# A change to a kernel

A Trainium2 kernel in raw Bass. Each change is traced through the code before it is run; then its result is given, and at the end why.

## The inputs

From the reference program:

~~~python
kernel_name = 'mk_decoder_postln_d2_seqx_r4_89a94b'
~~~

The reference program's inputs, by name, type and shape:

~~~text
x: float32 [8, 256, 512]
ctx_2048: float32 [8, 256, 512]
L0_attn_w_qkv: float32 [1536, 512]
L0_attn_w_out: float32 [512, 512]
L0_xattn_Wq: float32 [512, 512]
L0_xattn_bq: float32 [512]
L0_xattn_Wkv: float32 [512, 1024]
L0_xattn_bkv: float32 [1024]
L0_xattn_Wp: float32 [512, 512]
L0_xattn_bp: float32 [512]
L0_ffn_W0: float32 [2048, 512]
L0_ffn_bias0: float32 [2048]
L0_ffn_W1: float32 [512, 2048]
L0_ffn_bias1: float32 [512]
L1_attn_W_in: float32 [512, 1024]
L1_attn_conv_w: float32 [512, 512, 4]
L1_attn_conv_b: float32 [512]
L1_attn_W_x: float32 [512, 160]
L1_attn_W_dt: float32 [128, 512]
L1_attn_b_dt: float32 [512]
L1_attn_A_log: float32 [512, 16]
L1_attn_D: float32 [512]
L1_attn_W_out: float32 [512, 512]
L1_xattn_Wq: float32 [512, 512]
L1_xattn_Wg: float32 [512, 512]
L1_xattn_bg: float32 [512]
L1_xattn_Wkv: float32 [1024, 512]
L1_xattn_Wo: float32 [512, 512]
L1_ffn_gate: float32 [8, 512]
L1_ffn_expert_bias: float32 [8]
L1_ffn_w1: float32 [8, 256, 512]
L1_ffn_w2: float32 [8, 512, 256]
L1_ffn_w3: float32 [8, 256, 512]
L1_ffn_shared_w1: float32 [256, 512]
L1_ffn_shared_w2: float32 [512, 256]
L1_ffn_shared_w3: float32 [256, 512]
~~~

## The kernel

This version passes the check below. Parts that the changes do not touch are left out, as marked.

~~~python
from contextlib import ExitStack
import concourse.bass as bass
from concourse import mybir
F32 = mybir.dt.float32
F16 = mybir.dt.float16
BF16 = mybir.dt.bfloat16
I16 = mybir.dt.int16
ALU = mybir.AluOpType
ACT = mybir.ActivationFunctionType
AX = mybir.AxisListType
P = 128
B, S, D = 8, 256, 512
T = B * S
TT = T // P
TB = S // P
KD = D // P
H, HD = 16, 32
HQ = P // HD
EPS = 1e-5
SCALE = 1.0 / float(HD) ** 0.5
# ... lines 21 to 23 left out
ONE = 1
class Chain:
    def __init__(self, eng, sem, per=0, turn=0):
        self.eng, self.sem, self.per, self.turn, self.n = eng, sem, per, turn, 0
    def __call__(self, ins):
        self.n += 1
        ins.then_inc(self.sem, 1)
        self.eng.wait_ge(self.sem, ONE + self.turn * self.per + self.n)
    def end(self):
        assert self.n == self.per, (self.n, self.per)
def normalise(v, chain, y, out, ln, n):
    for t in range(TB):
        ins = v.bn_stats(ln.stats[:, t, :], y[:, t, :])
    chain(ins)
    v.sem_inc(ln.stats_seen, 1)
    for t in range(TB):
        ins = v.bn_aggr(ln.moments[:, t, :], ln.stats[:, t, :])
    chain(ins)
    v.tensor_scalar(ln.shifted[:, :], ln.moments[:, :, 1], EPS, None, ALU.add).then_inc(ln.shifted_ready, 1)
    v.wait_ge(ln.rstd_ready, ONE + n + 1)
    for t in range(TB):
        ins = v.tensor_scalar(out[:, t, :], y[:, t, :], ln.moments[:, t, 0:1], ln.rstd[:, t:t + 1],
                              ALU.subtract, ALU.mult)
    return ins
def inverse_root(g, ln, n):
    g.wait_ge(ln.shifted_ready, ONE + n + 1)
    g.tensor_tensor(ln.rstd[:, :], ln.shifted[:, :], ln.minus_half[:, :], ALU.pow).then_inc(ln.rstd_ready, 1)
class Norm:
    def __init__(self, p):
        self.stats = p.sb("stats", [P, TB, 6])
        self.moments = p.sb("moments", [P, TB, 2])
        self.shifted = p.sb("shifted", [P, TB])
        self.rstd = p.sb("rstd", [P, TB])
        self.minus_half = p.sb("minus_half", [P, TB])
        self.stats_seen = p.sem("stats_seen")
        self.half_set = p.sem("half_set")
        self.shifted_ready = p.sem("shifted_ready")
        self.rstd_ready = p.sem("rstd_ready")
def flat(a):
    return a.rearrange("p a b -> p (a b)")
# ... lines 64 to 67 left out
def transpose_tokens(pe, dst, src, ident):
    for t in range(TB):
        for c in range(KD):
            ins = pe.transpose(dst[:, c, t * P:(t + 1) * P], src[:, t, c * P:(c + 1) * P], ident[:, :])
    return ins
def to_features(pe, dst, w, at, xT, tiles=KD):
    for m in range(tiles):
        for c in range(KD):
            ins = pe.matmul(dst[:, m, :], w[:, c, at + m * P:at + (m + 1) * P], xT[:, c, :],
                            start=(c == 0), stop=(c == KD - 1))
    return ins
def to_tokens(pe, dst, xT, w, at=0, width=D, tiles=KD, first=True, last=True):
    for t in range(TB):
        for c in range(tiles):
            ins = pe.matmul(dst[:, t, :], xT[:, c, t * P:(t + 1) * P], w[:, c, at:at + width],
                            start=(first and c == 0), stop=(last and c == tiles - 1))
    return ins
def as_features(wide):
    return wide[:, :, :].rearrange("p t (a s) -> p (t a) s", s=S)
# ... lines 87 to 91 left out
def stream(sp, load, store, first_loaded=False):
# ... lines 93 to 102 left out
class Phase:
# ... lines 104 to 116 left out
        self.nc.all_engine_barrier()
    def __exit__(self, *a):
        return self.stack.__exit__(*a)
    def sb(self, name, shape, dt=F32):
        return self.stack.enter_context(self.nc.sbuf_tensor(f"{self.name}_{name}", shape, dt))
    def ps(self, name, shape, dt=F32):
        return self.stack.enter_context(self.nc.psum_tensor(f"{self.name}_{name}", shape, dt))
    def sem(self, name, start=ONE):
        self.sems.append(self.stack.enter_context(self.nc.semaphore(f"{self.name}_{name}")))
        if start:
            self.nc.gpsimd.sem_inc(self.sems[-1], start)
        return self.sems[-1]
    def block(self):
        self.nc.all_engine_barrier()
        return self.stack.enter_context(self.nc.Block())
def tokens(dram, b):
    return dram.rearrange("(b t p) d -> p b t d", p=P, t=TB)[:, bass.ds(b, 1), :, :].rearrange("p b t d -> p (b t) d")
def tiled(dram):
    return dram.rearrange("(k p) n -> p k n", p=P)
# ... lines 136 to 238 stand in the diff
                            rows = slice(r * HD, (r + 1) * HD)
                            ins = pe.matmul(oT_psum[rows, to * P:(to + 1) * P],
# ... lines 241 to 408 stand in the diff
                          ALU.add))
    chain(v.tensor_reduce(peak[:, :], heads(raw[:, :, :]), AX.X, ALU.max, apply_absolute_value=True))
    chain(v.tensor_scalar(scale[:, :], peak[:, :], factor / 127.0, 1e-8, ALU.mult, ALU.max))
    chain(v.reciprocal(inverse[:, :], scale[:, :]))
    if factor != 1.0:
        chain(v.tensor_scalar(inverse[:, :], inverse[:, :], factor, None, ALU.mult))
    chain(v.tensor_tensor(heads(raw[:, :, :]), heads(raw[:, :, :]),
                          inverse[:, :].rearrange("p (h o) -> p h o", o=1).to_broadcast([P, TB * H, HD]), ALU.mult))
def cross_projections(nc, A, x_in, keep):
    MOVES = 1 + TB * H // 8
    with Phase(nc, "xp") as p:
        w_q = p.sb("w_q", [P, KD, D])
        w_kv = p.sb("w_kv", [P, KD, 2 * D])
        b_q = p.sb("b_q", [P, D])
        b_k = p.sb("b_k", [P, D])
        b_v = p.sb("b_v", [P, KD])
        x = [p.sb(f"x{s}", [P, TB, D]) for s in (0, 1)]
        cT = [p.sb(f"cT{s}", [P, KD, S]) for s in (0, 1)]
        xT = p.sb("xT", [P, KD, S])
        raw = p.sb("raw", [P, TB, D])
        peak = p.sb("peak", [P, TB * H])
        scale = [p.sb(f"scale{i}", [P, TB * H]) for i in (0, 1)]
# ... lines 431 to 433 left out
        kT = p.sb("kT", [3 * HD, H, S], BF16)
# ... lines 435 to 437 left out
        k_split = [p.sb(f"k_split{s}", [P, TB, H, 3, HD], BF16) for s in (0, 1)]
# ... lines 439 to 442 left out
        wide = [p.ps(f"wide{s}", [P, TB, D]) for s in range(3)]
        vt_ps = [p.ps(f"vt_ps{s}", [P, TB, D], BF16) for s in (0, 1)]
        consts = p.sem("consts"); w_loaded = p.sem("w_loaded"); kv_loaded = p.sem("kv_loaded")
        x_loaded = [p.sem(f"x_loaded{s}") for s in (0, 1)]
        c_loaded = [p.sem(f"c_loaded{s}") for s in (0, 1)]
        xT_ps = p.sem("xT_ps"); xT_sb = p.sem("xT_sb")
        q_ps = p.sem("q_ps"); q_raw = p.sem("q_raw")
        k_ps = p.sem("k_ps"); k_raw = p.sem("k_raw")
        v_ps = p.sem("v_ps"); v_sb = p.sem("v_sb")
# ... lines 452 to 458 left out
        def steps(eng, step):
            step(0, 0, False)
            with eng.Fori(0, B // 2 - 1) as pair:
                step(pair * 2 + 1, 1, True)
                step(pair * 2 + 2, 0, True)
            step(B - 1, 1, True)
        @block.sync
        def _(sp):
            sp.dma_start(keep.ident[:, :], A["ident"]).then_inc(consts, 16)
            sp.dma_start(b_v[:, :], A["L0_xattn_bkv"][D:2 * D].rearrange("(k p) -> p k", p=P),
                         allow_slow_non_contiguous=True).then_inc(consts, 16)
            sp.dma_start(b_q[:, :], over_partitions(A["L0_xattn_bq"], D)).then_inc(consts, 16)
            sp.dma_start(b_k[:, :], over_partitions(A["L0_xattn_bkv"][0:D], D)).then_inc(consts, 16)
            sp.dma_start(w_kv[:, :, :], tiled(A["L0_xattn_Wkv"])).then_inc(kv_loaded, 16)
            sp.dma_start(w_q[:, :, :], tiled(A["L0_xattn_Wq"])).then_inc(w_loaded, 16)
            def load(pair, s):
                n = pair * 2 + s
                sp.wait_ge(xT_ps, ONE + pair * 2)
                sp.dma_start(x[s][:, :, :], tokens(x_in, n)).then_inc(x_loaded[s], 16)
                sp.wait_ge(v_ps, ONE + pair * 2)
                sp.dma_start(cT[s][:, :, :], tiled(A["ctxT"])[:, :, bass.ds(n * S, S)]).then_inc(c_loaded[s], 16)
            def keep_q_k(pair, s):
                n = pair * 2 + s
                sp.wait_ge(move_read, ONE + (n + 1) * MOVES)
                sp.sem_inc(sp_waited, 1)
                sp.dma_start(tiled(keep.qT)[:, :, bass.ds(n * S, S)], qT[:, :, :]).then_inc(kept, 16)
                sp.dma_start(keep.kT.rearrange("h r t -> r h t")[:, :, bass.ds(n * S, S)], kT[:, :, :]).then_inc(kept, 16)
# ... lines 486 to 488 left out
        def _(pe):
            pe.wait_ge(consts, ONE + 64)
            def move(n, s):
                for u in range(MOVES):
# ... lines 493 to 495 left out
                    if u == 0:
                        pe.wait_ge(q_int_ready, ONE + n + 1)
                        pe.wait_ge(keep.ident_b_ready, ONE + 1)
                        ins = transpose_tokens(pe, as_features(bank), q_int, keep.ident_b)
                    else:
                        if u == 1:
                            pe.wait_ge(k_split_ready, ONE + n + 1)
                        t, first = (u - 1) // 2, (u - 1) % 2 * 8
# ... lines 504 to 544 left out
            for i in range(TT // TB):
                if i >= 2:
                    pe.wait_ge(vt_read, ONE + i - 1)
                for t in range(TB):
                    for m in range(KD):
                        at = (i * TB + t) * P
# ... lines 551 to 554 left out
        def _(act):
            act.wait_ge(consts, ONE + 64)
            act.activation(keep.ident_b[:, :], keep.ident[:, :], ACT.Copy).then_inc(keep.ident_b_ready, 1)
            def move_out(n, s):
                act.wait_ge(kept, ONE + n * 32)
                for u in range(MOVES):
# ... lines 561 to 564 left out
                    else:
                        t, first = (u - 1) // 2, (u - 1) % 2 * 8
# ... lines 567 to 569 left out
            def step(n, s, has_move):
                act.wait_ge(xT_ps, ONE + n + 1)
                act.wait_ge(q_ps, ONE + n)
                act.activation(flat(xT[:, :, :]), flat(wide[0][:, :, :]), ACT.Copy).then_inc(xT_sb, 1)
                if has_move:
                    move_out(n - 1, 1 - s)
# ... lines 576 to 584 left out
        def _(v):
# ... lines 586 to 614 left out
            end = Chain(v, tail)
# ... lines 616 to 623 left out
        def _(g):
            with g.Fori(0, B // 2) as pair:
                for s in (0, 1):
                    n = pair * 2 + s
                    chain = Chain(g, chain_g, 5, n)
                    part = lambda i: k_split[s][:, :, :, i, :].rearrange("p t h d -> p (t h) d")
# ... lines 630 to 642 left out
SLOTS = 3
RING = 4
LAG = 3
AHEAD = 2
KEYS = T // 2
LOOKS = 3
WHOLE = 2.0 ** 24
def cross_heads(nc, keep):
    with Phase(nc, "xh") as p:
# ... lines 652 to 654 left out
        scale = [p.sb(f"scale{s}", [P, TT]) for s in range(SLOTS)]
        minus = [p.sb(f"minus{s}", [P, TT]) for s in range(SLOTS)]
        prob = [p.sb(f"prob{s}", [P, T], I16) for s in range(RING)]
        probT = [p.sb(f"probT{s}", [P, TT, P], I16) for s in range(RING)]
        top = [p.sb(f"top{s}", [P, LOOKS]) for s in range(RING)]
        low = [p.sb(f"low{s}", [P, 1]) for s in range(RING)]
        bias = [p.sb(f"bias{s}", [P, 1]) for s in range(RING)]
        total = [p.sb(f"total{s}", [P, 2, TT]) for s in range(SLOTS)]
        both = p.sb("both", [P, TT])
        inv = p.sb("inv", [P, TT])
        seen = [p.ps("seen0", [P, 2 * D]), p.ps("seen1", [P, D])]
        sc = [p.ps(f"sc{i}", [P, KEYS]) for i in (0, 1)]
# ... lines 667 to 670 left out
        turned = [p.sem(f"turned{s}") for s in range(RING)]
# ... lines 672 to 680 left out
        def look(t, k):
            first = t % 2
# ... lines 683 to 685 left out
        def _(sp):
            def load(h, s):
                for a in range(3):
                    rows = slice(a * HD, (a + 1) * HD)
# ... lines 690 to 721 left out
            def values(h, s, t):
                pe.wait_ge(turned[t % RING], ONE + 16 * (h * LAPS + t // RING + 1))
                if t == 0:
                    pe.wait_ge(v_ready, ONE + 3 * h + 3)
                    pe.wait_ge(o_read, ONE + h)
                for b in range(TT):
                    ins = pe.matmul(o[:, t, :], probT[t % RING][:, b, :].bitcast(F16), v_head[s][:, b, :],
                                    start=(b == 0), stop=(b == TT - 1))
                ins.then_inc(tile_done, 1)
# ... lines 731 to 832 left out
        oT = p.sb("oT", [P, KD, S])
        y = p.sb("y", [P, TB, D])
        y_out = [p.sb(f"y_out{s}", [P, TB, D]) for s in (0, 1)]
        ln = Norm(p)
        oT_psum = [p.ps(f"oT_psum{s}", [P, KD, S]) for s in (0, 1)]
        y_psum = [p.ps(f"y_psum{s}", [P, TB, D]) for s in (0, 1)]
        w_loaded = p.sem("w_loaded")
        x_loaded = [p.sem(f"x_loaded{s}") for s in (0, 1)]
        o_loaded = [p.sem(f"o_loaded{s}") for s in (0, 1)]
        stored = [p.sem(f"stored{s}") for s in (0, 1)]
        oT_ps = p.sem("oT_ps"); oT_sb = p.sem("oT_sb"); y_ps = p.sem("y_ps"); y_read = p.sem("y_read")
# ... lines 844 to 922 left out
def cross_attention(nc, A, x_in, x_out):
    with Phase(nc, "xa") as keep:
        keep.ident = keep.sb("ident", [P, P])
        keep.ident_b = keep.sb("ident_b", [P, P], BF16)
        keep.qT = nc.dram_tensor("xa_qT", [D, T], BF16, kind="Internal").ap()
        keep.kT = nc.dram_tensor("xa_kT", [H, 3 * HD, T], BF16, kind="Internal").ap()
        keep.v_int = keep.sb("v_int", [P, TT, D], BF16)
        keep.q_scale = keep.sb("q_scale", [P, TT, H])
        keep.v_scale = keep.sb("v_scale", [P, KD])
        keep.ident_b_ready = keep.sem("ident_b_ready")
        cross_projections(nc, A, x_in, keep)
        keep.o = keep.sb("o", [P, TT, D])
# ... lines 935 to 947 left out
        ident = p.sb("ident", [P, P])
        x = [p.sb(f"x{s}", [P, TB, D]) for s in (0, 1)]
        xT = p.sb("xT", [P, KD, S], F16)
# ... lines 951 to 953 left out
        y_out = [p.sb(f"y_out{s}", [P, TB, D]) for s in (0, 1)]
        ln = Norm(p)
# ... lines 956 to 959 left out
        consts = p.sem("consts")
        w_loaded = [p.sem(f"w_loaded{i}") for i in (0, 1)]
        top_ready = p.sem("top_ready"); rest_ready = p.sem("rest_ready"); mid_ready = p.sem("mid_ready")
        split = p.sem("split")
        x_loaded = [p.sem(f"x_loaded{s}") for s in (0, 1)]
        x_free = [p.sem(f"x_free{s}") for s in (0, 1)]
        stored = [p.sem(f"stored{s}") for s in (0, 1)]
        xT_ps = p.sem("xT_ps"); xT_sb = p.sem("xT_sb"); hid_ps = p.sem("hid_ps"); hid_sb = p.sem("hid_sb")
        y_ps = p.sem("y_ps"); y_read = p.sem("y_read"); y_done = p.sem("y_done"); chain_v = p.sem("chain_v")
# ... lines 969 to 972 left out
        def steps(eng, step):
            with eng.Fori(0, B // 2 - 1) as pair:
                step(pair * 2, 0, True)
                step(pair * 2 + 1, 1, True)
            step(B - 2, 0, True)
            step(B - 1, 1, False)
# ... lines 979 to 1009 left out
            def turn_input(n, s):
                pe.wait_ge(x_loaded[s], ONE + (n - s) * 8 + 16)
                pe.wait_ge(xT_sb, ONE + n)
                transpose_tokens(pe, as_features(xT_psum), x[s], ident).then_inc(xT_ps, 1)
# ... lines 1014 to 1047 left out
            def turned(n):
                act.wait_ge(xT_ps, ONE + n + 1)
                act.wait_ge(hid_ps, ONE + n * HALVES)
                act.activation(flat(xT[:, :, :]), flat(xT_psum[:, :, :]), ACT.Copy).then_inc(xT_sb, 1)
            def step(n, s, more):
                act.wait_ge(y_ps, ONE + n - s)
                for m in range(KF):
                    if m % 2 == 0:
                        act.wait_ge(hid_ps, ONE + n * HALVES + m // 2 + 1)
                    ins = act.activation(hid[s][:, m, :], hid_psum[m // 2 % 3][:, m % 2, :], ACT.Gelu,
                                         bias=b0[:, m:m + 1])
                    if m % 2:
                        ins.then_inc(hid_sb, 1)
                if more:
                    turned(n + 1)
# ... lines 1063 to 1093 left out
def state_space(nc, A, x_in, x_out):
# ... lines 1095 to 1098 left out
    RING = 4
    BANKS = 4
# ... lines 1101 to 1110 left out
        w_out = p.sb("w_out", [P, KD, D])
        ident = p.sb("ident", [P, P])
# ... lines 1113 to 1118 left out
        xT = [p.sb(f"xT{s}", [P, KD, S]) for s in (0, 1)]
# ... lines 1120 to 1136 left out
        ln = Norm(p)
        bank = [p.ps(f"bank{i}", [P, D]) for i in range(BANKS)]
        turned = [p.ps(f"turned{i}", [P, D]) for i in range(BANKS)]
        b_dram = nc.dram_tensor("ss_states", [2, N * S], F32, kind="Internal").ap()
        consts = p.sem("consts"); a_exp = p.sem("a_exp"); a_ready = p.sem("a_ready"); w_loaded = p.sem("w_loaded")
        conv_loaded = p.sem("conv_loaded"); rest_loaded = p.sem("rest_loaded"); padded = p.sem("padded")
        diag_ready = p.sem("diag_ready")
        x_loaded = p.sem("x_loaded"); res_loaded = p.sem("res_loaded"); stored = p.sem("stored")
# ... lines 1145 to 1149 left out
        y_done = p.sem("y_done"); chain_y = p.sem("chain_y"); waited = p.sem("waited")
        v_waited = p.sem("v_waited")
        block = p.block()
        def run(eng, step):
            step(-1, 0, False, False, False, True)
            step(-1, 1, False, False, True, True)
            step(0, 0, False, True, True, True)
            with eng.Fori(0, (B - 4) // 2) as pair:
                step(pair, 1, True, True, True, True)
                step(pair + 1, 0, True, True, True, True)
            h = B // 2
            step(h - 2, 1, True, True, True, True)
            step(h - 1, 0, True, True, True, False)
            step(h - 1, 1, True, True, False, False)
            step(h, 0, True, False, False, False)
# ... lines 1165 to 1235 left out
                def turn(q, s, k):
                    c = chunk_of(q, s, k)
                    pe.wait_ge(scanned, ONE + c + 1)
                    for t in range(TB):
                        r = (k * TB + t) % BANKS
                        if not (isinstance(q, int) and c < BANKS // TB):
                            pe.wait_ge(summed, ONE + c * TB + t - BANKS + 1)
                        for m in range(KD):
                            ins = pe.transpose(turned[r][:, m * P:(m + 1) * P], state[k % RING][:, m, t * P:(t + 1) * P],
                                               ident[:, :])
                        ins.then_inc(turn_ready, 1)
# ... lines 1247 to 1421 left out
                def copy(out, src, j):
                    act.activation(out, src, ACT.Copy).then_inc(freed[place(s, j)], 1)
# ... lines 1424 to 1602 left out
        ident = p.sb("ident", [P, P])
# ... lines 1604 to 1608 left out
        xT = p.sb("xT", [P, KD, S])
        low = p.sb("low", [P, TB * D])
        k = p.sb("k", [P, TB, D])
        val = p.sb("val", [P, TB, D])
# ... lines 1613 to 1618 left out
        oT = p.sb("oT", [P, KD, S])
        y = p.sb("y", [P, TB, D])
        y_out = [p.sb(f"y_out{s}", [P, TB, D]) for s in (0, 1)]
        ln = Norm(p)
# ... lines 1623 to 1625 left out
        consts = p.sem("consts"); w_loaded = p.sem("w_loaded"); kv_loaded = p.sem("kv_loaded"); ones_set = p.sem("ones_set")
        x_loaded = [p.sem(f"x_loaded{s}") for s in (0, 1)]
# ... lines 1628 to 1630 left out
        xT_ps = p.sem("xT_ps"); xT_sb = p.sem("xT_sb"); k_ps = p.sem("k_ps"); k_sb = p.sem("k_sb")
        v_ps = p.sem("v_ps"); v_sb = p.sem("v_sb"); q_ps = p.sem("q_ps"); q_sb = p.sem("q_sb")
# ... lines 1633 to 1635 left out
        oT_ps = p.sem("oT_ps"); oT_sb = p.sem("oT_sb"); y_ps = p.sem("y_ps"); y_read = p.sem("y_read"); y_done = p.sem("y_done")
        chain_v = p.sem("chain_v"); chain_y = p.sem("chain_y")
        block = p.block()
        def steps(eng, step):
            step(0, 0, False, True)
            with eng.Fori(0, B // 2 - 1) as pair:
                step(pair * 2 + 1, 1, True, True)
                step(pair * 2 + 2, 0, True, True)
            step(B - 1, 1, True, True)
            step(B, 0, True, False)
# ... lines 1646 to 1786 left out
def experts(nc, A, x_in, x_out):
    E = 8
# ... lines 1789 to 1798 left out
        bias = p.sb("bias", [P, E])
        order = p.sb("order", [P, E])
        ident = p.sb("ident", [P, P])
        ident_b = p.sb("ident_b", [P, P], BF16)
        x = [p.sb(f"x{s}", [P, TB, D]) for s in (0, 1)]
        xT = p.sb("xT", [P, KD, S])
# ... lines 1805 to 1818 left out
        y_out = [p.sb(f"y_out{s}", [P, TB, D]) for s in (0, 1)]
        ln = Norm(p)
# ... lines 1821 to 1823 left out
        tp = [p.ps(f"tp{i}", [P, KD, S], BF16) for i in (0, 1)]
        consts = p.sem("consts"); ident_ready = p.sem("ident_ready"); s_loaded = p.sem("s_loaded"); e_loaded = p.sem("e_loaded", start=0)
        x_loaded = [p.sem(f"x_loaded{s}") for s in (0, 1)]
        x_free = [p.sem(f"x_free{s}") for s in (0, 1)]
        stored = [p.sem(f"stored{s}") for s in (0, 1)]
        xT_ps = p.sem("xT_ps"); xT_sb = p.sem("xT_sb"); r_ps = p.sem("r_ps"); r_exp = p.sem("r_exp")
        xe_ready = p.sem("xe_ready"); tp_ps = p.sem("tp_ps"); tp_sb = p.sem("tp_sb")
        up_ps = p.sem("up_ps"); act_ready = p.sem("act_ready"); hid_ready = p.sem("hid_ready"); down = p.sem("down")
        y_read = p.sem("y_read"); y_done = p.sem("y_done"); chain_r = p.sem("chain_r"); chain_y = p.sem("chain_y")
        block = p.block()
        UPS = E + 1
        def steps(eng, step):
            with eng.Fori(0, B // 2 - 1) as pair:
                step(pair * 2, 0, True)
                step(pair * 2 + 1, 1, True)
            step(B - 2, 0, True)
            step(B - 1, 1, False)
# ... lines 1841 to 1867 left out
            def turn_input(n, s):
                pe.wait_ge(x_loaded[s], ONE + (n - s) * 8 + 16)
                for t, bank in enumerate((up1[1], up3[1])):
                    for c in range(KD):
                        ins = pe.transpose(bank[:, :, :].rearrange("p k s -> p (k s)")[:, c * P:(c + 1) * P],
                                           x[s][:, t, c * P:(c + 1) * P], ident[:, :])
                ins.then_inc(xT_ps, 1)
# ... lines 1875 to 1885 left out
                def turn(e):
                    pe.wait_ge(xe_ready, ONE + n * E + e + 1)
                    pe.wait_ge(tp_sb, ONE + n * E + e - 1) if e >= 2 else pe.wait_ge(tp_sb, ONE + n * E)
                    transpose_tokens(pe, tp[e % 2], xe[e % 2], ident_b).then_inc(tp_ps, 1)
# ... lines 1890 to 2027 left out
    keep = np.stack([late, early, late], 1)
# ... lines 2029 to 2056 left out
    A = {k[3:]: nc.dram_tensor(k, a.shape, mybir.dt.from_np(a.dtype), kind="ExternalInput").ap()
         for k, a in arrays.items()}
# ... lines 2059 to 2062 left out
~~~

## The check

Each version is built for the chip and then run in the instruction-level simulator with its race detector on. The run must end, and the outputs must be finite and agree with the reference within bounds. A version can fail by a data race, a semaphore race, a deadlock, NaN or inf, wrong values, a read of memory that it has not written, or a refusal by the build. The simulator fills memory that was never written with NaN and refuses most reads of bytes that still belong to an earlier tile.

## Change 1, to the kernel above

~~~diff
--- before.py
+++ after.py
@@ -136,103 +136,115 @@
 def over_partitions(dram, n):
     return dram.rearrange("(a n) -> a n", a=1).to_broadcast([P, n])
 def self_attention(nc, A, x_in, x_out):
+    K, V, Y, Q = range(4)
+    TURNS = 3 * KD + TB
     with Phase(nc, "sa") as p:
-        w_qkv = p.sb("w_qkv", [P, KD, 3 * D])
+        w_qkv = [p.sb(f"w_{name}", [P, KD, D]) for name in "qkv"]
         w_out = p.sb("w_out", [P, KD, D])
         ident = p.sb("ident", [P, P])
         mask = p.sb("mask", [P, 3, P])
         x = p.sb("x", [P, TB, D])
-        xT = p.sb("xT", [P, KD, S])
+        xT = [p.sb(f"xT{s}", [P, KD, S]) for s in (0, 1)]
         q = [p.sb(f"q{s}", [P, KD, S]) for s in (0, 1)]
         k = [p.sb(f"k{s}", [P, KD, S]) for s in (0, 1)]
         val = [p.sb(f"val{s}", [P, TB, D]) for s in (0, 1)]
-        masked = [p.sb(f"masked{s}", [P, HQ, 3, P]) for s in (0, 1)]
-        prob = [p.sb(f"prob{s}", [P, HQ, 3, P]) for s in (0, 1)]
-        probT = [p.sb(f"probT{s}", [P, HQ, P]) for s in range(3)]
+        masked = [p.sb(f"masked{s}", [P, HQ, 3 * P]) for s in (0, 1)]
+        prob = [p.sb(f"prob{j}", [P, HQ, 3 * P]) for j in range(KD)]
+        probT = [p.sb(f"probT{i}", [P, HQ, P]) for i in range(3)]
         top = p.sb("top", [P, HQ, 2])
         neg = [p.sb(f"neg{s}", [P, HQ, 2]) for s in (0, 1)]
         total = [p.sb(f"total{s}", [P, HQ, 2]) for s in (0, 1)]
         inv = p.sb("inv", [P, HQ, 2])
-        oT = p.sb("oT", [P, KD, S])
+        oT = [p.sb(f"oT{s}", [P, KD, S]) for s in (0, 1)]
         y = p.sb("y", [P, TB, D])
         y_out = p.sb("y_out", [P, TB, D])
         ln = Norm(p)
         oT_psum = p.ps("oT_psum", [P, S])
-        wide = p.ps("wide", [P, TB, D])
+        wide = [p.ps(f"wide{i}", [P, D]) for i in (0, 1)]
         sc = p.ps("sc", [P, HQ, D])
         tp = p.ps("tp", [P, HQ, P])
-        consts = p.sem("consts"); w_loaded = p.sem("w_loaded"); wo_loaded = p.sem("wo_loaded")
+        consts = p.sem("consts"); mask_loaded = p.sem("mask_loaded"); w_loaded = [p.sem(f"w_{name}_loaded") for name in "qkv"]; wo_loaded = p.sem("wo_loaded")
         x_loaded = p.sem("x_loaded"); res_loaded = p.sem("res_loaded"); stored = p.sem("stored")
-        xT_ps = p.sem("xT_ps"); xT_sb = p.sem("xT_sb")
-        q_ps = p.sem("q_ps"); q_sb = p.sem("q_sb")
-        k_ps = p.sem("k_ps"); k_sb = p.sem("k_sb")
-        v_ps = p.sem("v_ps"); v_sb = p.sem("v_sb")
+        wide_full = [p.sem(f"wide_full{i}") for i in (0, 1)]; wide_free = [p.sem(f"wide_free{i}") for i in (0, 1)]
         sc_ps = p.sem("sc_ps"); sc_read = p.sem("sc_read")
-        neg_ready = p.sem("neg_ready"); prob_ready = p.sem("prob_ready")
+        neg_ready = p.sem("neg_ready"); prob_ready = p.sem("prob_ready"); normed = p.sem("normed")
         tp_ps = p.sem("tp_ps"); tp_sb = p.sem("tp_sb")
-        normed = p.sem("normed"); oT_ps = p.sem("oT_ps"); oT_sb = p.sem("oT_sb")
-        y_ps = p.sem("y_ps"); y_read = p.sem("y_read"); y_done = p.sem("y_done")
-        chain_s = p.sem("chain_s"); chain_n = p.sem("chain_n"); chain_y = p.sem("chain_y")
+        oT_ps = p.sem("oT_ps"); oT_sb = p.sem("oT_sb"); y_done = p.sem("y_done")
+        chain_s = p.sem("chain_s"); chain_n = p.sem("chain_n"); chain_y = p.sem("chain_y"); v_waited = p.sem("v_waited")
         block = p.block()
-        def steps(eng, step, after_first=False):
-            if not after_first:
-                step(-1, 1, False, False, True)
-            step(0, 0, False, True, True)
+        def run(eng, step):
+            step(-2, 0, False, False, False, True)
+            step(-1, 1, False, False, True, True)
+            step(0, 0, False, True, True, True)
             with eng.Fori(0, (B - 4) // 2) as pair:
-                step(pair * 2 + 1, 1, True, True, True)
-                step(pair * 2 + 2, 0, True, True, True)
-            step(B - 3, 1, True, True, True)
-            step(B - 2, 0, True, True, True)
-            step(B - 1, 1, True, True, False)
-            step(B, 0, True, False, False)
+                step(pair * 2 + 1, 1, True, True, True, True)
+                step(pair * 2 + 2, 0, True, True, True, True)
+            step(B - 3, 1, True, True, True, True)
+            step(B - 2, 0, True, True, True, False)
+            step(B - 1, 1, True, True, False, False)
+            step(B, 0, True, False, False, False)
+        def uses(n, use):
+            return (n + 2) * 4 + use
+        def turn(n, j, i):
+            return (n + 2) * TURNS + 3 * j + min(j, TB) + i
+        def wait_full(eng, n, use, i):
+            eng.wait_ge(wide_full[i], ONE + uses(n, use) + 1)
+            return wide[i]
+        def group(n, s, j, back, after):
+            if j < KD:
+                return (n, s, j) if back else None
+            return (n + 1, 1 - s, j - KD) if after else None
         @block.sync
         def _(sp):
             sp.dma_start(ident[:, :], A["ident"]).then_inc(consts, 16)
             sp.dma_start(x[:, :, :], tokens(x_in, 0)).then_inc(x_loaded, 16)
-            sp.dma_start(w_qkv[:, :, :], tiled(A["w_qkvT"])).then_inc(w_loaded, 16)
-            sp.dma_start(mask[:, :, :], A["window_mask"]).then_inc(consts, 16)
+            for i in range(3):
+                sp.dma_start(w_qkv[i][:, :, :], tiled(A["w_qkvT"])[:, :, i * D:(i + 1) * D]).then_inc(w_loaded[i], 16)
+            sp.dma_start(mask[:, :, :], A["window_mask"]).then_inc(mask_loaded, 16)
             sp.dma_start(w_out[:, :, :], tiled(A["w_outT"])).then_inc(wo_loaded, 16)
-            def step(n, s, has_y, back, has_a):
-                if has_y:
+            def step(n, s, post, back, after, later):
+                if post:
                     sp.wait_ge(y_done, ONE + n - 1)
                     sp.dma_start(y[:, :, :], tokens(x_in, n - 1)).then_inc(res_loaded, 16)
-                if has_a and not (isinstance(n, int) and n + 2 >= B):
-                    sp.wait_ge(xT_ps, ONE + n + 2)
-                    sp.dma_start(x[:, :, :], tokens(x_in, n + 2)).then_inc(x_loaded, 16)
-                if has_y:
+                if later and not (isinstance(n, int) and n + 3 >= B):
+                    sp.wait_ge(tp_ps, ONE + turn(n, 1, 3) + 1)
+                    sp.dma_start(x[:, :, :], tokens(x_in, n + 3)).then_inc(x_loaded, 16)
+                if post:
                     sp.wait_ge(y_done, ONE + n)
                     sp.dma_start(tokens(x_out, n - 1), y_out[:, :, :]).then_inc(stored, 16)
-            steps(sp, step)
+            run(sp, step)
             sp.wait_ge(stored, ONE + 16 * B)
         @block.gpsimd
         def _(g):
             inverse_roots(g, ln)
         @block.tensor
         def _(pe):
-            def scores(n, s, j):
-                pe.wait_ge(sc_read, ONE + n * KD + j)
-                if j == 0:
-                    pe.wait_ge(k_sb, ONE + n + 1)
-                for at, q_at, k_at, width in ((0, 0, 0, P), (P, P, 0, S)):
+            pe.wait_ge(consts, ONE + 16)
+            def step(n, s, post, back, after, later):
+                def scores(n, s, j):
+                    pe.wait_ge(sc_read, ONE + n * KD + j)
+                    if j == 0:
+                        pe.wait_ge(wide_free[1], ONE + uses(n - 1, K) + 1)
+                    for at, q_at, k_at, width in ((0, 0, 0, P), (P, P, 0, S)):
+                        for r in range(HQ):
+                            rows = slice(r * HD, (r + 1) * HD)
+                            ins = pe.matmul(sc[:, r, at:at + width], q[s][rows, j, q_at:q_at + P],
+                                            k[s][rows, j, k_at:k_at + width], start=True, stop=True,
+                                            tile_position=(r * HD, 0))
+                    ins.then_inc(sc_ps, 1)
+                def turned(j, i, src):
+                    pe.wait_ge(tp_sb, ONE + turn(n, j, i))
                     for r in range(HQ):
-                        rows = slice(r * HD, (r + 1) * HD)
-                        ins = pe.matmul(sc[:, r, at:at + width], q[s][rows, j, q_at:q_at + P],
-                                        k[s][rows, j, k_at:k_at + width], start=True, stop=True,
-                                        tile_position=(r * HD, 0))
-                ins.then_inc(sc_ps, 1)
-            def step(n, s, has_y, back, has_a):
-                def values(j, between):
-                    between(0)
-                    pe.wait_ge(normed, ONE + n * KD + j + 1)
-                    for part in range(3):
-                        pe.wait_ge(tp_sb, ONE + (n * KD + j) * 3 + part)
-                        for r in range(HQ):
-                            ins = pe.transpose(tp[:, r, :], prob[j % 2][:, r, part, :], ident[:, :])
-                        ins.then_inc(tp_ps, 1)
-                        between(part + 1)
-                    pe.wait_ge(tp_sb, ONE + (n * KD + j) * 3 + 3)
+                        ins = pe.transpose(tp[:, r, :], src(r), ident[:, :])
+                    ins.then_inc(tp_ps, 1)
+                def not_turned(j, i):
+                    pe.wait_ge(tp_sb, ONE + turn(n, j, i))
+                    pe.sem_inc(tp_ps, 1)
+                    pe.sem_inc(tp_sb, 1)
+                def values(j):
+                    pe.wait_ge(tp_sb, ONE + turn(n, j, 2) + 1)
                     if j == 0:
-                        pe.wait_ge(v_sb, ONE + n + 1)
+                        pe.wait_ge(wide_free[1], ONE + uses(n - 1, V) + 1)
                     pe.wait_ge(oT_sb, ONE + n * KD + j)
                     for to, t, part, start, stop in ((0, 0, 0, True, True), (1, 0, 1, True, False), (1, 1, 2, False, True)):
                         for r in range(HQ):
@@ -241,168 +253,173 @@
                                             val[s][:, t, (j * HQ + r) * HD:(j * HQ + r + 1) * HD],
                                             probT[part][:, r, :], start=start, stop=stop, tile_position=(0, r * HD))
                     ins.then_inc(oT_ps, 1)
-                def output(i):
-                    if not has_y:
+                def quarter(use, i, there):
+                    half = i // 2
+                    if i % 2 == 0:
+                        pe.wait_ge(wide_free[half], ONE + uses(n, use))
+                    if not there:
+                        if i % 2 == 1:
+                            pe.sem_inc(wide_full[half], 1)
+                            pe.sem_inc(wide_free[half], 1)
                         return
-                    t, first = i // 2, i % 2 == 0
-                    if i == 0:
+                    out = wide[half]
+                    if use in (K, Q):
+                        src = xT[1 - s] if use == K else xT[s]
+                        w = w_qkv[1] if use == K else w_qkv[0]
+                        for c in range(KD):
+                            ins = pe.matmul(out[:, (i % 2) * S:(i % 2 + 1) * S], w[:, c, i * P:(i + 1) * P], src[:, c, :],
+                                            start=(c == 0), stop=(c == KD - 1))
+                    else:
+                        src, w = (xT[1 - s], w_qkv[2]) if use == V else (oT[1 - s], w_out)
+                        for c in range(KD // 2) if i % 2 == 0 else range(KD // 2, KD):
+                            ins = pe.matmul(out[:, :], src[:, c, half * P:(half + 1) * P], w[:, c, :],
+                                            start=(c == 0), stop=(c == KD - 1))
+                    if i % 2 == 1:
+                        ins.then_inc(wide_full[half], 1)
+                there = {K: after, V: after, Y: post, Q: later}
+                for j, use in enumerate((K, V, Y, Q)):
+                    ready = group(n, s, j + 2, back, after)
+                    if ready:
+                        scores(*ready)
+                    if isinstance(n, int):
+                        if n == -2 and use == Q:
+                            pe.wait_ge(w_loaded[0], ONE + 16)
+                        if n == -1 and use in (K, V):
+                            pe.wait_ge(w_loaded[1 if use == K else 2], ONE + 16)
+                        if n == 1 and use == Y:
+                            pe.wait_ge(wo_loaded, ONE + 16)
+                    if use == Q and later:
+                        pe.wait_ge(tp_sb, ONE + turn(n, 1, 3) + 1)
+                    if use == Y and post:
                         pe.wait_ge(oT_sb, ONE + n * KD)
-                        pe.wait_ge(v_sb, ONE + (n + 1 if back else n))
-                    for c in range(0, KD // 2) if first else range(KD // 2, KD):
-                        ins = pe.matmul(wide[:, t, :], oT[:, c, t * P:(t + 1) * P], w_out[:, c, :],
-                                        start=(c == 0), stop=(c == KD - 1))
-                    if i == 3:
-                        ins.then_inc(y_ps, 1)
-                def turn_input():
-                    pe.wait_ge(x_loaded, ONE + 16 * (n + 2))
-                    if has_y:
-                        pe.wait_ge(y_read, ONE + n)
-                    elif back:
-                        pe.wait_ge(v_sb, ONE + n + 1)
-                    transpose_tokens(pe, as_features(wide), x, ident).then_inc(xT_ps, 1)
-                def project(at, before, ready):
-                    def piece(m):
-                        if not has_a:
-                            return
-                        if m == 0:
-                            pe.wait_ge(before, ONE + n + 2)
-                        for c in range(KD):
-                            ins = pe.matmul(as_features(wide)[:, m, :], w_qkv[:, c, at + m * P:at + (m + 1) * P],
-                                            xT[:, c, :], start=(c == 0), stop=(c == KD - 1))
-                        if m == KD - 1:
-                            ins.then_inc(ready, 1)
-                    return piece
-                def project_v(i):
-                    if not has_a:
-                        return
-                    t = i // 2
-                    if i == 0:
-                        pe.wait_ge(k_sb, ONE + n + 2)
-                    for c in range(0, KD // 2) if i % 2 == 0 else range(KD // 2, KD):
-                        ins = pe.matmul(wide[:, t, :], xT[:, c, t * P:(t + 1) * P], w_qkv[:, c, 2 * D:3 * D],
-                                        start=(c == 0), stop=(c == KD - 1))
-                    if i == 3:
-                        ins.then_inc(v_ps, 1)
-                pieces = (output, project(0, xT_sb, q_ps), project(D, q_sb, k_ps), project_v)
-                for r, between in enumerate(pieces):
+                    quarter(use, 0, there[use])
+                    for i in range(3):
+                        if back:
+                            if i == 0:
+                                pe.wait_ge(normed, ONE + n * KD + j + 1)
+                            turned(j, i, lambda r: prob[j][:, r, i * P:(i + 1) * P])
+                        else:
+                            not_turned(j, i)
+                        quarter(use, i + 1, there[use])
+                    if j < TB:
+                        if later:
+                            if j == 0:
+                                pe.wait_ge(x_loaded, ONE + 16 * (n + 3))
+                            turned(j, 3, lambda r: x[:, j, r * P:(r + 1) * P])
+                        else:
+                            not_turned(j, 3)
                     if back:
-                        values(r, between)
-                    else:
-                        if r == 1 and has_a:
-                            pe.wait_ge(w_loaded, ONE + 16)
-                        for i in range(4):
-                            between(i)
-                    if r == 0 and has_a:
-                        turn_input()
-                    if back and r + 2 < HQ:
-                        scores(n, s, r + 2)
-                    elif r + 2 >= HQ and has_a and back:
-                        scores(n + 1, 1 - s, r + 2 - HQ)
-                if has_a and not back:
-                    scores(n + 1, 1 - s, 0)
-                    scores(n + 1, 1 - s, 1)
-            pe.wait_ge(consts, ONE + 32)
-            step(-1, 1, False, False, True)
-            pe.wait_ge(wo_loaded, ONE + 16)
-            steps(pe, step, after_first=True)
-        def ahead(n, s, r, back, has_a, do):
-            if r < HQ and back:
-                do(n, s, r)
-            elif r >= HQ and has_a:
-                do(n + 1, 1 - s, r - HQ)
+                        values(j)
+            run(pe, step)
         @block.scalar
         def _(act):
-            def exps(n, s, r):
-                act.wait_ge(neg_ready, ONE + n * HQ + r + 1)
-                if not (isinstance(n, int) and n * HQ + r < 2):
-                    act.wait_ge(tp_ps, ONE + (n * HQ + r - 1) * 3)
-                for j in range(HQ):
-                    act.activation(prob[r % 2][:, j, 0, :], masked[r % 2][:, j, 0, :], ACT.Exp, scale=SCALE,
-                                   bias=neg[r % 2][:, j, 0:1], accum_out=total[r % 2][:, j, 0:1])
-                    ins = act.activation(prob[r % 2][:, j, 1:3, :].rearrange("p a b -> p (a b)"),
-                                         masked[r % 2][:, j, 1:3, :].rearrange("p a b -> p (a b)"), ACT.Exp,
-                                         scale=SCALE, bias=neg[r % 2][:, j, 1:2],
-                                         accum_out=total[r % 2][:, j, 1:2])
+            def exps(n, s, j):
+                act.wait_ge(neg_ready, ONE + n * KD + j + 1)
+                if not (isinstance(n, int) and n == 0):
+                    act.wait_ge(oT_ps, ONE + (n - 1) * KD + j + 1)
+                for r in range(HQ):
+                    act.activation(prob[j][:, r, 0:P], masked[j % 2][:, r, 0:P], ACT.Exp, scale=SCALE,
+                                   bias=neg[j % 2][:, r, 0:1], accum_out=total[j % 2][:, r, 0:1])
+                    ins = act.activation(prob[j][:, r, P:], masked[j % 2][:, r, P:], ACT.Exp, scale=SCALE,
+                                         bias=neg[j % 2][:, r, 1:2], accum_out=total[j % 2][:, r, 1:2])
                 ins.then_inc(prob_ready, 1)
-            def step(n, s, has_y, back, has_a):
-                copy = lambda dst, src: act.activation(flat(dst[:, :, :]), flat(src[:, :, :]), ACT.Copy)
-                for r in range(HQ):
-                    ahead(n, s, r + 1, back, has_a, exps) if back else None
-                    if r == 0 and has_a:
-                        act.wait_ge(xT_ps, ONE + n + 2)
-                        copy(xT, wide).then_inc(xT_sb, 1)
-                    if r == 1 and has_a:
-                        act.wait_ge(q_ps, ONE + n + 2)
-                        copy(q[1 - s], wide).then_inc(q_sb, 1)
-                    if r == 2 and has_a:
-                        act.wait_ge(k_ps, ONE + n + 2)
-                        copy(k[1 - s], wide).then_inc(k_sb, 1)
-                    if r == 3 and has_a:
-                        act.wait_ge(v_ps, ONE + n + 2)
-                        copy(val[1 - s], wide).then_inc(v_sb, 1)
+            def step(n, s, post, back, after, later):
+                def keep(use, i):
+                    src = wait_full(act, n, use, i)
+                    if use == V:
+                        out, src = val[1 - s][:, i, :], src[:, :]
+                    else:
+                        out = (k[1 - s] if use == K else q[s])[:, 2 * i:2 * i + 2, :].rearrange("p m t -> p (m t)")
+                        src = src[:, :]
+                    act.activation(out, src, ACT.Copy).then_inc(wide_free[i], 1)
+                there = {K: after, V: after, Y: False, Q: later}
+                for j, use in enumerate((K, V, Y, Q)):
+                    if there[use]:
+                        keep(use, 0)
+                    ready = group(n, s, j + 2, back, after)
+                    if ready:
+                        exps(*ready)
+                    if there[use]:
+                        keep(use, 1)
                     if back:
-                        act.wait_ge(oT_ps, ONE + n * KD + r + 1)
-                        if r == 0:
-                            act.wait_ge(y_ps, ONE + n)
-                        act.activation(oT[:, r, :], oT_psum[:, :], ACT.Copy).then_inc(oT_sb, 1)
-                if has_a and not back:
-                    exps(n + 1, 1 - s, 0)
-            steps(act, step)
+                        act.wait_ge(oT_ps, ONE + n * KD + j + 1)
+                        if j == 0 and post:
+                            act.wait_ge(wide_full[1], ONE + uses(n - 1, Y) + 1)
+                        act.activation(oT[s][:, j, :], oT_psum[:, :], ACT.Copy).then_inc(oT_sb, 1)
+            run(act, step)
         @block.vector
         def _(v):
-            v.wait_ge(consts, ONE + 32)
-            def soften(n, s, r):
-                chain = Chain(v, chain_s, 2, n * HQ + r)
-                v.wait_ge(sc_ps, ONE + n * HQ + r + 1)
-                if not (isinstance(n, int) and n * HQ + r < 2):
-                    v.wait_ge(prob_ready, ONE + n * HQ + r - 1)
-                chain(v.tensor_tensor(masked[r % 2][:, :, :, :].rearrange("p j a c -> p j (a c)"), sc[:, :, 0:3 * P],
-                                      mask[:, :, :].rearrange("p (o a) c -> p o (a c)", o=1)
-                                      .to_broadcast([P, HQ, 3 * P]), ALU.add))
-                v.sem_inc(sc_read, 1)
-                v.tensor_reduce(top[:, :, 0], masked[r % 2][:, :, 0, :], AX.X, ALU.max)
-                chain(v.tensor_reduce(top[:, :, 1], masked[r % 2][:, :, 1:3, :].rearrange("p j a c -> p j (a c)"),
-                                      AX.X, ALU.max))
-                v.tensor_scalar(neg[r % 2][:, :, :], top[:, :, :], -SCALE, None, ALU.mult)\
-                    .then_inc(neg_ready, 1)
-            def divide(n, s, r):
-                v.wait_ge(prob_ready, ONE + n * HQ + r + 1)
-                Chain(v, chain_n, 1, n * HQ + r)(v.reciprocal(inv[:, :, :], total[r % 2][:, :, :]))
-                v.tensor_tensor(prob[r % 2][:, :, 0, :], prob[r % 2][:, :, 0, :],
-                                inv[:, :, 0:1].to_broadcast([P, HQ, P]), ALU.mult)
-                v.tensor_tensor(prob[r % 2][:, :, 1:3, :].rearrange("p j a c -> p j (a c)"),
-                                prob[r % 2][:, :, 1:3, :].rearrange("p j a c -> p j (a c)"),
-                                inv[:, :, 1:2].to_broadcast([P, HQ, S]), ALU.mult).then_inc(normed, 1)
-            def copies(n, s, r):
-                for part in range(3):
-                    v.wait_ge(tp_ps, ONE + (n * HQ + r) * 3 + part + 1)
-                    v.wait_ge(oT_ps, ONE + n * HQ + r)
-                    v.tensor_copy(probT[part][:, :, :], tp[:, :, :]).then_inc(tp_sb, 1)
-            def step(n, s, has_y, back, has_a):
-                last = Chain(v, chain_y, 3, n - 1)
-                for r in range(HQ):
+            v.wait_ge(mask_loaded, ONE + 16)
+            def mask_scores(n, s, j):
+                v.wait_ge(sc_ps, ONE + n * KD + j + 1)
+                if not (isinstance(n, int) and n * KD + j < 2):
+                    v.wait_ge(prob_ready, ONE + n * KD + j - 1)
+                v.tensor_tensor(masked[j % 2][:, :, :], sc[:, :, 0:3 * P],
+                                mask[:, :, :].rearrange("p (o a) c -> p o (a c)", o=1).to_broadcast([P, HQ, 3 * P]),
+                                ALU.add).then_inc(sc_read, 1)
+            def maxima(n, s, j):
+                v.wait_ge(sc_read, ONE + n * KD + j + 1)
+                v.tensor_reduce(top[:, :, 0], masked[j % 2][:, :, 0:P], AX.X, ALU.max)
+                v.tensor_reduce(top[:, :, 1], masked[j % 2][:, :, P:], AX.X, ALU.max).then_inc(chain_s, 1)
+                v.wait_ge(chain_s, ONE + n * KD + j + 1)
+                v.tensor_scalar(neg[j % 2][:, :, :], top[:, :, :], -SCALE, None, ALU.mult).then_inc(neg_ready, 1)
+            def divide(n, s, j):
+                v.wait_ge(prob_ready, ONE + n * KD + j + 1)
+                v.reciprocal(inv[:, :, :], total[j % 2][:, :, :]).then_inc(chain_n, 1)
+                v.wait_ge(chain_n, ONE + n * KD + j + 1)
+                v.tensor_tensor(prob[j][:, :, 0:P], prob[j][:, :, 0:P], inv[:, :, 0:1].to_broadcast([P, HQ, P]), ALU.mult)
+                v.tensor_tensor(prob[j][:, :, P:], prob[j][:, :, P:], inv[:, :, 1:2].to_broadcast([P, HQ, S]), ALU.mult)\
+                    .then_inc(normed, 1)
+            def step(n, s, post, back, after, later):
+                def copy(j, i, out):
+                    v.wait_ge(tp_ps, ONE + turn(n, j, i) + 1)
+                    v.tensor_copy(out, tp[:, :, :]).then_inc(tp_sb, 1)
+                def add(t):
+                    if t == 0:
+                        v.wait_ge(res_loaded, ONE + 16 * n)
+                    src = wait_full(v, n, Y, t)
+                    v.tensor_tensor(y[:, t, :], src[:, :], y[:, t, :], ALU.add).then_inc(wide_free[t], 1)
+                    v.wait_ge(wide_free[t], ONE + uses(n, Y) + 1)
+                    v.sem_inc(v_waited, 1)
+                    v.bn_stats(ln.stats[:, t, :], y[:, t, :]).then_inc(ln.stats_seen, 1)
+                for j in range(KD):
+                    ready = group(n, s, j + 2, back, after)
+                    if ready:
+                        mask_scores(*ready)
                     if back:
-                        copies(n, s, r)
-                        if r + 1 < HQ:
-                            divide(n, s, r + 1)
-                    if r == 0 and has_y:
-                        v.wait_ge(y_ps, ONE + n)
-                        v.wait_ge(res_loaded, ONE + 16 * n)
-                        last(v.tensor_tensor(y[:, :, :], wide[:, :, :], y[:, :, :], ALU.add))
-                        v.sem_inc(y_read, 1)
+                        if j > 0 or post:
+                            v.wait_ge(oT_ps, ONE + n * KD + j)
+                        copy(j, 0, probT[0][:, :, :])
+                    if ready:
+                        maxima(*ready)
                     if back:
-                        if r + 1 == HQ and has_a:
-                            divide(n + 1, 1 - s, 0)
-                        ahead(n, s, r + 2, back, has_a, soften)
-                    if r == 0 and has_y:
+                        copy(j, 1, probT[1][:, :, :])
+                    if j == 3 and post:
+                        add(1)
+                    ready = group(n, s, j + 1, back, after)
+                    if ready:
+                        divide(*ready)
+                    if back:
+                        copy(j, 2, probT[2][:, :, :])
+                    if j < TB and later:
+                        copy(j, 3, xT[s][:, :, j * P:(j + 1) * P])
+                    if j == 2 and post:
+                        add(0)
+                    if j == 3 and post:
+                        v.wait_ge(ln.stats_seen, ONE + 2 * n)
+                        v.sem_inc(v_waited, 1)
+                        for t in range(TB):
+                            ins = v.bn_aggr(ln.moments[:, t, :], ln.stats[:, t, :])
+                        ins.then_inc(chain_y, 1)
+                        v.wait_ge(chain_y, ONE + n)
+                        v.tensor_scalar(ln.shifted[:, :], ln.moments[:, :, 1], EPS, None, ALU.add).then_inc(ln.shifted_ready, 1)
+                        v.wait_ge(ln.rstd_ready, ONE + n)
                         v.wait_ge(stored, ONE + 16 * (n - 1))
-                        normalise(v, last, y, y_out, ln, n - 1).then_inc(y_done, 1)
-                        last.end()
-                if has_a and not back:
-                    soften(n + 1, 1 - s, 0)
-                    soften(n + 1, 1 - s, 1)
-                    divide(n + 1, 1 - s, 0)
-            steps(v, step)
+                        for t in range(TB):
+                            ins = v.tensor_scalar(y_out[:, t, :], y[:, t, :], ln.moments[:, t, 0:1], ln.rstd[:, t:t + 1],
+                                                  ALU.subtract, ALU.mult)
+                        ins.then_inc(y_done, 1)
+            run(v, step)
 def quantise_rows(v, chain, ps, bias, raw, peak, scale, inverse, factor):
     heads = lambda a: a.rearrange("p t (h d) -> p (t h) d", d=HD)
     chain(v.tensor_tensor(raw[:, :, :], ps[:, :, :], bias.rearrange("p (o d) -> p o d", o=1).to_broadcast([P, TB, D]),
~~~

### Trace

1. Hunk by hunk:
 - Allocations: `w_qkv` becomes three tensors; `xT` and `oT` become two each; `prob` goes from two to four; `wide` becomes two one-bank PSUM tensors; the per-result semaphores become `wide_full`/`wide_free`.
 - Helpers: `run` goes through n = -2..8 with `post, back, after, later`; `uses` numbers the tenancies of `wide`; `turn` numbers those of `tp`; `group` picks the score group one or two ahead.
 - SP: q, k and v weights are loaded apart, `mask_loaded` is new, and x is loaded for n+3.
 - PE: `scores`, `turned`, `not_turned`, `values`, `quarter`, and the weight waits under `isinstance(n, int)`.
 - ACT: `exps` into `prob[j]`, `keep` from `wide[i]`, `oT[s]`.
 - DVE: `mask_scores`, `maxima`, `divide`, `copy`, `add`, and the norm inlined.

2. Space. Per partition in bytes: w_qkv 24576, w_out 8192, ident 512, mask 1536, x 4096, xT/q/k/val 8192 each, masked 12288, prob 24576, probT 6144, oT 8192, y and y_out 8192. The sum is 131072 plus small tensors, well below about 208 KiB. PSUM: oT_psum, two `wide`, four banks of `sc`, and `tp` make 8 banks, the same layout as before. This closes.

3. Turn counts. TURNS = 14. j=0 gives 0..3, j=1 gives 4..7, j=2 starts at 6+2 = 8, j=3 at 9+2 = 11 and ends at 13. No gap. At n = -2, `not_turned` takes 0, 1, 2, then `turned(0,3)` waits `tp_sb` ONE+3, and DVE `copy(0,3)` waits `tp_ps` ONE+4. Can PE's own `sem_inc(tp_ps, 1)` overtake a transpose's increment? `pe.wait_ge(tp_sb, ONE + turn(n, j, i))` demands the preceding copy, which waited for that transpose. This closes, and so does the double incrementer of `tp_sb`.

4. Tenancies of `wide`. Every use begins with `pe.wait_ge(wide_free[half], ONE + uses(n, use))` at i = 0 and 2. A skipped use raises full and free at i = 1 and 3, after that wait. K, V, Q are freed by ACT, Y by DVE, one increment per tenancy. K quarters share a bank in disjoint columns. Each starts with c == 0 after the former quarter is complete, and `start` clears bits, not data, as the Trainium skill's PSUM page says. The split groups of V and Y have only transposes into another bank between them. No fault.

5. Deadlock at a middle trip, n = 3. PE j=3, quarter 2 of Q waits for `add(1)`. DVE reaches `add(1)` after `copy(3,1)`, and PE issues `turned(3,1)` before quarter 2. ACT's `exps(3,2)` at j=0 needs `maxima(3,2)`, which follows `copy(0,0)`; that needs `turned(0,0)`, which needs `normed` from `divide(3,0)` in step 2. Quarter 2 of K at j=0 needs Q half 1 of step 2, kept after `exps(3,1)`, whose scores stood first at j=3. No cycle appears.

6. Double buffers. `q[s]` is rewritten at j=3 of step n, after scores (n,2) and (n,3) at j=0, 1; `wide_full` orders ACT behind them. `k[1-s]` and `val[1-s]` belonged to n-1, whose readers ended in step n-1. `xT[s]` was last read by V of step n-1, before the transposes that `copy(j,3)` waits for. `prob[j]` is rewritten after `oT_ps` reaches (n-1)*4+j+1. `oT[s]` is rewritten after `wide_full[1]` of Y in step n-1. `masked` and `neg` are held by `prob_ready` g-1. `total` is protected because `neg_ready` of group g follows `divide` of g-2 on DVE. All close.

7. SP and the norm. Step -2 loads token 1 after `tp_ps` ONE+8, and PE at n = -1 waits `x_loaded` ONE+32. Step 4 loads token 7, step 5 skips. `stats_seen` gains two per posted step, and the wait is ONE+2n. `rstd_ready` ONE+n matches the first root at n = 1. The body of `inverse_roots` is left out.

8. Weights: which wait covers each DMA? `w_loaded[0]` is waited under `n == -2 and use == Q`, and `run` calls `step(-2, 0, ...)` with a plain int. `w_loaded[1]` and `[2]` are waited under n == -1, again an int. Both close. The old unconditional `pe.wait_ge(wo_loaded, ONE + 16)` is removed, and in its place stands:
 `if isinstance(n, int):` ... `if n == 1 and use == Y: pe.wait_ge(wo_loaded, ONE + 16)`.
 Is there an int call with n = 1? The int calls are -2, -1, 0, then B-3 = 5, 6, 7, 8. Step 1 comes from `with eng.Fori(0, (B - 4) // 2) as pair: step(pair * 2 + 1, 1, True, True, True, True)`. There n is an expression of the loop register, so `isinstance(n, int)` is false. The line is never emitted; `wo_loaded` is waited nowhere in the function.

9. Does something else order that load before its reader? The writer is `sp.dma_start(w_out[:, :, :], ...).then_inc(wo_loaded, 16)`. The first reader is `quarter(Y, ...)` in the first loop trip with `src, w = ... (oT[1 - s], w_out)`. PE's other waits concern `x_loaded`, `tp_sb`, `oT_sb`, `wide_free` and `normed`. Later x loads go out on the same SP queue after w_out, yet the Trainium skill's DMA page says that completion is not FIFO per issuing engine and that only the full 16 means all data landed. DVE's `res_loaded` and `mask_loaded` belong to other DMAs too. Nothing orders the write of w_out with the matmul read.

10. Weighing. The tenancies, buffers and counts hold up. The missing wait on `wo_loaded` is independent of the schedule: the read is unordered in every run, even if the 1 MiB has normally landed by step 1 and the values would come out right. The forecast is that the race detector reports the w_out DMA against the output-projection matmul, ahead of any wrong value. The doubt left is whether the detector counts DMAs of one queue as ordered.

Verdict before the run: it fails with a data race (chance of passing: 8 in 100).

### Result

The version passed the check. It also gave the right result on a Trainium2 chip.

## Why change 1 passed

A near version failed with a semaphore race:

~~~text
SemaphoreRace: PE (I-197) waits for semaphore $104 sa_consts >= 17, which can be met by SP (I-93) (incremented it to 17) and also by SP (I-98) (incremented it to 33): on hardware the wait may pass after either.
~~~

From that version to this one:

~~~diff
--- before.py
+++ after.py
@@ -164,5 +164,5 @@
         sc = p.ps("sc", [P, HQ, D])
         tp = p.ps("tp", [P, HQ, P])
-        consts = p.sem("consts"); w_loaded = [p.sem(f"w_{name}_loaded") for name in "qkv"]; wo_loaded = p.sem("wo_loaded")
+        consts = p.sem("consts"); mask_loaded = p.sem("mask_loaded"); w_loaded = [p.sem(f"w_{name}_loaded") for name in "qkv"]; wo_loaded = p.sem("wo_loaded")
         x_loaded = p.sem("x_loaded"); res_loaded = p.sem("res_loaded"); stored = p.sem("stored")
         wide_full = [p.sem(f"wide_full{i}") for i in (0, 1)]; wide_free = [p.sem(f"wide_free{i}") for i in (0, 1)]
@@ -201,5 +201,5 @@
             for i in range(3):
                 sp.dma_start(w_qkv[i][:, :, :], tiled(A["w_qkvT"])[:, :, i * D:(i + 1) * D]).then_inc(w_loaded[i], 16)
-            sp.dma_start(mask[:, :, :], A["window_mask"]).then_inc(consts, 16)
+            sp.dma_start(mask[:, :, :], A["window_mask"]).then_inc(mask_loaded, 16)
             sp.dma_start(w_out[:, :, :], tiled(A["w_outT"])).then_inc(wo_loaded, 16)
             def step(n, s, post, back, after, later):
@@ -350,5 +350,5 @@
         @block.vector
         def _(v):
-            v.wait_ge(consts, ONE + 32)
+            v.wait_ge(mask_loaded, ONE + 16)
             def mask_scores(n, s, j):
                 v.wait_ge(sc_ps, ONE + n * KD + j + 1)
~~~

The place nearest to breaking is the constants semaphore. PE needs only `ident`, and `pe.wait_ge(consts, ONE + 16)` asks for 17. In this version the `ident` DMA is the only one that raises `consts`; the mask DMA ends in `.then_inc(mask_loaded, 16)`, and DVE waits `v.wait_ge(mask_loaded, ONE + 16)`. One increment can therefore meet each wait.

The near version sent the mask to `consts` as well. Its message names that wait: `sa_consts >= 17`, met by SP I-93 (to 17) and by SP I-98 (to 33). Those are likely the `ident` and mask DMAs. The old DVE wait for `ONE + 32` asked for both; the new PE wait asked for one of two. The message supplies the rule: a wait must not be satisfiable by an increment that it did not count, unless that increment is ordered after the wait or after the increments that it counted.

The unwaited `w_out` load has an indirect order. SP issues it before the x load of step -2, and PE waits for that load with `pe.wait_ge(x_loaded, ONE + 16 * (n + 3))` at n = -1, long before Y at n = 1. The Trainium skill's DMA page says that each engine's semaphore write lands after every earlier write of that engine. Both transfers have 128 partitions, so likely k = 16 each, and the full count covers `w_out`. That the detector accepts it for the same reason is likely.

The trace in hindsight. The forecast was wrong. Step 8 is right that `if n == 1 and use == Y:` never holds for an int n, so no wait on `wo_loaded` is emitted. Step 9 went wrong: "Nothing orders the write of w_out with the matmul read." It took the page's "not FIFO" sentence without its condition, which is a later DMA on fewer engines than the earlier one. The same passage makes the increment a strongly ordered write. The x load of token 1 is issued after `w_out`, likely spans the same 16 engines, and PE waits for its full count at n = -1. The printed SP order and the 128-partition shapes would have pointed to this. Step 9's list of PE's other waits also leaves out `sc_read`. Step 10 repeats the error of step 9 in "the read is unordered in every run".

Step 8 and step 1 also passed over `mask_loaded` without asking which increments can meet `pe.wait_ge(consts, ONE + 16)`, the risk that the near version's run exposes. The recounted totals in steps 2, 3 and 7 hold.

To carry over. When a wait is lowered to cover only the first of several DMAs on one semaphore, give the others their own semaphore, unless their increments are ordered after the wait or after the first DMA's increment. When a DMA's own wait is missing, check whether a later DMA from the same issuer, on the same 16 engines, is waited for in full before calling a race.
